# A change to a kernel

A Trainium2 kernel in raw Bass. Each change is traced through the code before it is run; then its result is given, and at the end why.

## The inputs

The reference program's inputs, by name, type and shape:

~~~text
x: float32 [4, 512, 256]
cond_1024: float32 [4, 256]
L0_cond_adaln_mamba_w: float32 [256, 768]
L0_cond_adaln_mamba_b: float32 [768]
L0_cond_adaln_mlp_w: float32 [256, 768]
L0_cond_adaln_mlp_b: float32 [768]
L0_cond_mlp_w1: float32 [256, 512]
L0_cond_mlp_w2: float32 [256, 512]
L0_cond_mlp_w3: float32 [512, 256]
L0_cond_fwd_in_w: float32 [256, 1024]
L0_cond_fwd_xproj_w: float32 [512, 640]
L0_cond_fwd_dt_bias: float32 [512]
L0_cond_fwd_A_log: float32 [512, 64]
L0_cond_fwd_D: float32 [512]
L0_cond_fwd_out_w: float32 [512, 256]
L0_cond_bwd_in_w: float32 [256, 1024]
L0_cond_bwd_xproj_w: float32 [512, 640]
L0_cond_bwd_dt_bias: float32 [512]
L0_cond_bwd_A_log: float32 [512, 64]
L0_cond_bwd_D: float32 [512]
L0_cond_bwd_out_w: float32 [512, 256]
L1_cond_mat_qkv_w: float32 [768, 256]
L1_cond_q_bias: float32 [256]
L1_cond_v_bias: float32 [256]
L1_cond_scale_mul: float32 [1, 16, 1, 1]
L1_cond_proj_w: float32 [256, 256]
L1_cond_proj_b: float32 [256]
L1_cond_ada_w: float32 [1536, 256]
L1_cond_ada_b: float32 [1536]
L1_cond_fc1_w: float32 [1024, 256]
L1_cond_fc1_b: float32 [1024]
L1_cond_fc2_w: float32 [256, 1024]
L1_cond_fc2_b: float32 [256]
~~~

## The kernel

This version passes the check below. Parts that the changes do not touch are left out, as marked.

~~~python
from contextlib import ExitStack
import concourse.bass as bass
from concourse import mybir
F32 = mybir.dt.float32
BF16 = mybir.dt.bfloat16
ALU = mybir.AluOpType
ACT = mybir.ActivationFunctionType
AX = mybir.AxisListType
P = 128
B = 4
L = 512
D = 256
DI = 512
NS = 64
HID = 512
FF = 1024
H = 16
HD = D // H
TT = L // P
KD = D // P
KI = DI // P
KH = HID // P
KF = FF // P
# ... lines 24 to 26 left out
STEPS = TT * NG
# ... lines 28 to 38 left out
PAIR = 2
PAIRS = KI // PAIR
ROWS = 4
TURNS = NS // ROWS
HALF = ROWS // 2
SLOTS = 2
BATCH_ROWS = 2 * NS
# ... lines 46 to 51 stand in the diff
INFLOW_BANKS = 2
GUEST_BANK = 2
SUM_LAG = KI + 2
# ... lines 55 to 76 left out
EPS_MAMBA = 1e-5
EPS_LN = 1e-6
EPS_NORM = 1e-12
MAX_SCALE_MUL = 4.605170185988092
SHIFT, SCALE = 0, 1
GATE_MAMBA, GATE_MLP, GAMMA1, GAMMA2 = range(4)
Q_BIAS, V_BIAS, PROJ_B, FC2_B = range(4)
# ... lines 84 to 106 left out
def build(nc, inp, out):
    ctx = ExitStack()
    with ctx:
        def sb(name, shape, dtype=F32):
            return ctx.enter_context(nc.sbuf_tensor(name, shape, dtype))
        def sem(name):
            return ctx.enter_context(nc.semaphore(name))
        ident = sb("ident", [P, P])
# ... lines 115 to 118 left out
        gate = sb("gate", [P, 4, D])
        minus_half = sb("minus_half", [P, 1])
        in_w = sb("in_w", [P, KD, 2 * DI])
        fc1_w = in_w
        xproj_w = sb("xproj_w", [P, KI, DI + 2 * NS])
        fc2_w = xproj_w[:].rearrange("p k n -> p (k n)")[:, 0:KF * D].rearrange("p (k d) -> p k d", d=D)
# ... lines 125 to 131 left out
        out_w = sb("out_w", [P, 2, KI, D])
        w3 = sb("w3", [P, KH, D])
        qkv_w = sb("qkv_w", [P, KD, 3 * D])
        row_b = sb("row_b", [P, 4, D])
# ... lines 136 to 138 left out
        proj_w = sb("proj_w", [P, KD, D])
        fc1_b = sb("fc1_b", [P, KF])
        x_in = sb("x_in", [P, TT, D])
        x_ahead = sb("x_ahead", [P, TT, D])
        stats = sb("stats", [P, TT, 6])
        mean_var = sb("mean_var", [P, TT, 2])
        var_eps = sb("var_eps", [P, TT])
        std = sb("std", [P, TT])
        rstd = sb("rstd", [P, TT])
        x_norm = sb("x_norm", [P, TT, D])
        h_ssm = sb("h_ssm", [P, KD, L])
        xs = sb("xs", [P, KI, L])
        silu_z = sb("silu_z", [P, 2, TT, DI])
        dt = sb("dt", [P, 2, KI, L])
        part = sb("part", [P, KI, L])
        dtx = part
        x_ssm, x_mlp = [part[:, 2 * i:2 * i + 2, :].rearrange("p r l -> p (r l)").rearrange("p (t d) -> p t d", d=D) for i in range(2)]
        x_att = x_ssm
# ... lines 157 to 159 left out
        inflow_tok = sb("inflow_tok", [P, SLOTS, TT - 1, DI])
        y_gated = sb("y_gated", [P, 2, KI, L])
        decay = sb("decay", [P, SLOTS * KI, L])
        states = sb("states", [P, SLOTS * KI, L])
        c_rows = sb("c_rows", [P, 2, HALF, L])
        c_spill = nc.dram_tensor("c_spill", [2 * B, TURNS, 2, HALF * L], F32).ap()
# ... lines 166 to 172 stand in the diff
        gate_all = decay[:].rearrange("p k l -> p (k l)").rearrange("p (b g d) -> p b g d", b=B, g=4)
# ... lines 174 to 179 stand in the diff
        qk_sq = state[:, :, :]
        v_ones = silu_z[:, 1, :, :].rearrange("p k (h e) -> p k h e", e=LANE)
# ... lines 182 to 191 left out
        o_rows = state[:, 0:2, :].rearrange("p r l -> p (r l)").rearrange("p (t d) -> p t d", d=D)
        o_t = state[:, 2:2 + KD, :]
        silu_a = state
        ab = after_inflow[:, 0:KH, :]
        gelu_h = y_gated[:, :, :, :].rearrange("p a k l -> p (a k) l")
        banks = [ctx.enter_context(nc.psum_tensor(f"bank{i}", [P, 512], F32))[:] for i in range(8)]
        guest = banks[GUEST_BANK:GUEST_BANK + 2]
        first_loaded = sem("first_loaded")
        ssm_loaded = sem("ssm_loaded")
        rest_loaded = sem("rest_loaded")
        x_loaded = sem("x_loaded")
        ahead_loaded = sem("ahead_loaded")
        gate_loaded = sem("gate_loaded")
        gate_spilled = sem("gate_spilled")
        fc2_loaded = sem("fc2_loaded")
# ... lines 207 to 227 left out
        ln_stat = sem("ln_stat")
        ln_aggr = sem("ln_aggr")
        ln_var = sem("ln_var")
# ... lines 231 to 250 left out
        c_loaded = [sem("c_loaded_first"), sem("c_loaded_second")]
# ... lines 252 to 260 left out
        dtx_tok_ready = sem("dtx_tok_ready")
# ... lines 262 to 265 left out
        scanned = sem("scanned")
        weighed = sem("weighed")
# ... lines 268 to 277 stand in the diff
        mlp_ready = sem("mlp_ready")
        qkv_mm = sem("qkv_mm")
        q_ready = sem("q_ready")
        k_ready = sem("k_ready")
        v_ready = sem("v_ready")
        sq_ready = sem("sq_ready")
# ... lines 284 to 304 left out
        o_t_ready = sem("o_t_ready")
        pads_zero = sem("pads_zero")
        fc1_mm = sem("fc1_mm")
        fc1_ready = sem("fc1_ready")
        FIRST = ["cond", "mod_w", "mod_b", "gate_w", "gate_b"]
        SSM = ["dt_b", "a_log", "d_skip", "out_w"]
        REST = ["w3", "qkv_w", "row_b", "scale_mul", "proj_w", "fc1_b"]
        home = dict(cond=cond[:], mod_w=mod_w, mod_b=mod_b[:], gate_w=gate_w, gate_b=gate_b, dt_b=dt_b[:], a_log=a_log[:],
                    d_skip=d_skip[:], out_w=out_w[:], w3=w3[:], qkv_w=qkv_w[:], row_b=row_b[:], scale_mul=scale_mul[:],
                    proj_w=proj_w[:], fc1_b=fc1_b[:])
        ROW_INPUTS = ("gate_b", "row_b", "scale_mul")
        def load(eng, name, signal):
            src = inp[name].partition_broadcast(P) if name in ROW_INPUTS else inp[name]
            if name == "scale_mul":
                src = inp[name][0, :].partition_broadcast(P)
            eng.dma_start(home[name], src).then_inc(signal, 16)
        RES = 4
        x_of = [x_in, x_ssm, x_mlp, x_att, x_out]
# ... lines 323 to 339 left out
        def _(sp):
# ... lines 341 to 355 left out
            def spread_rows(b, r):
                n, m, half = b * 2 + r // NS, r % NS // ROWS, r % ROWS // HALF
# ... lines 358 to 376 left out
            sp.wait_ge(b_tok_mm, 1)
            for kc in range(KI):
                load_xproj(1, kc)
            def batch(b, last):
                for r in range(0, BATCH_ROWS, HALF):
                    d, at = r // NS, r % NS
                    if at == 0:
                        sp.wait_ge(c_spilled, (b * 2 + d + 1) * 16)
                    spread_rows(b, r)
                    if d == 0 and at == 2:
                        sp.dma_start(x_in[:], x_rows[b]).then_inc(x_loaded, 16)
                    if d == 0 and at == 4 and not last:
                        sp.dma_start(x_ahead[:], x_rows[b + 1]).then_inc(ahead_loaded, 16)
# ... lines 390 to 395 stand in the diff
                        sp.wait_ge(in_mm, (b * 2 + d + 2) * 2 * KI)
                    if at in (24, 26):
                        if d == 0 and not last:
                            load_in(0, (at - 24) // HALF)
                        elif (d == 0) == last:
                            load_fc1((at - 24) // HALF)
                    if at == 54 and (d == 0 or not last):
                        sp.wait_ge(b_tok_mm, b * 2 + d + 2)
# ... lines 404 to 407 left out
                sp.wait_ge(mlp_mm, (b + 1) * 2 * KH)
                sp.dma_start(fc2_w, inp["fc2_w"]).then_inc(fc2_loaded, 16)
                if not last:
                    sp.wait_ge(lanes_turned, (b + 1) * NG)
                    sp.wait_ge(fc1_mm, (b + 1) * KF)
                    for kc in range(KD):
                        load_in(1, kc)
# ... lines 415 to 421 stand in the diff
            sp.wait_ge(out_stored, 16 * (B + 1))
        @block.gpsimd
        def _(pool):
            pool.memset(ident[:], 0.0).then_inc(ident_zero, 1)
            pool.wait_ge(ident_zero, 1)
            pool.affine_select(out=ident[:], in_=ident[:], compare_op=ALU.not_equal, fill=1.0, base=0,
# ... lines 428 to 430 left out
            for d in range(2):
                for k in range(KI):
                    pool.tensor_scalar(d_diag[:, d, k, :], ident[:], d_skip[:, d, k:k + 1], None,
                                       ALU.mult).then_inc(diag_ready, 1)
# ... lines 435 to 437 left out
            pool.sem_inc(weighed, WEIGH_CREDIT)
            def prepare(n, d, s):
                if s in DTX_AT:
                    k = DTX_AT.index(s)
                    pool.wait_ge(dt_ready, n * KI + k + 1)
                    pool.tensor_tensor(dtx[:, k, :], dt[:, d, k, :], xs[:, k, :], ALU.mult).then_inc(dtx_ready, 1)
            def look_ahead(b, s):
                if s == AHEAD_POWER_AT:
                    pool.wait_ge(ahead_var, b + 1)
                    pool.tensor_tensor(rstd[:], var_eps[:], minus_half[:].to_broadcast([P, TT]), ALU.pow).then_inc(ahead_power, 1)
# ... lines 448 to 454 stand in the diff
                    pool.tensor_tensor(pair, pair, c_row, ALU.mult).then_inc(weighed, 1)
            for s in range(NS):
                look_ahead(0, s)
            for s in range(NS):
                prepare(0, 0, s)
            def batch(b, last):
                for r in range(BATCH_ROWS):
                    d, s = r // NS, r % NS
                    weigh(b, r)
                    if d == 0 or not last:
# ... lines 465 to 480 stand in the diff
        def _(act):
            act.wait_ge(first_loaded, 16 * len(FIRST))
# ... lines 483 to 487 left out
            def ln(b, i):
                n = (b * 3 + i - 1) * TT
                def shift(t):
                    act.wait_ge(ln_turned, n + t + 1)
                    for f in range(KD):
                        act.activation(h_t[:, f, t * P:(t + 1) * P], banks[LN_BANK + t % 2][:, f * P:(f + 1) * P], ACT.Identity,
                                       bias=mod[:, i, SHIFT, f, b:b + 1], scale=mod[:, i, SCALE, f, b:b + 1]).then_inc(ln_ready, 1)
                for t in range(TT):
                    act.wait_ge(ln_var, n + t + 1)
# ... lines 497 to 503 stand in the diff
            def prepare(n, d, s):
                if s in TANH_AT:
                    m = TANH_AT.index(s)
                    if m == 0:
                        act.preload_act_table_set("exp_and_others")
                    act.wait_ge(in_mm, n * 2 * KI + m + 1)
                    if m >= KI:
                        act.wait_ge(in_ready, n * 2 * KI + m - KI + 1)
                    act.activation(part[:, m % KI, :], guest[m % 2], ACT.Tanh).then_inc(tanh_ready, 1)
                if s in DT_EXP_AT:
                    k = DT_EXP_AT.index(s)
                    if k == 0:
                        act.preload_act_table_set("natural_log_exp_and_others")
                    act.wait_ge(dt_capped, n * KI + k + 1)
                    act.activation(part[:, k, :], part[:, k, :], ACT.Exp).then_inc(dt_exp, 1)
                if s in DT_LOG_AT:
                    k = DT_LOG_AT.index(s)
                    act.wait_ge(dt_exp, n * KI + k + 1)
                    act.activation(part[:, k, :], part[:, k, :], ACT.Ln, bias=1.0).then_inc(dt_log, 1)
                if s == B_COPY_AT:
                    act.wait_ge(b_tok_mm, n + 1)
                    act.activation(b_tok[:, d, :, :].rearrange("p t s -> p (t s)"), guest[1][:, 0:TT * NS],
                                   ACT.Copy).then_inc(b_tok_ready, 1)
                if s in DTX_COPY_AT:
                    k = DTX_COPY_AT.index(s)
                    act.wait_ge(dtx_turned, n * KI + k + 1)
                    act.activation(dtx_tok[:, d, :, k * P:(k + 1) * P], guest[k % 2].rearrange("p (t c) -> p t c", c=P),
                                   ACT.Copy).then_inc(dtx_tok_ready, 1)
# ... lines 532 to 558 left out
            def batch(b, last):
                for r in range(BATCH_ROWS):
                    d, s = r // NS, r % NS
# ... lines 562 to 564 left out
                    if d == 0 or not last:
                        prepare(b * 2 + d + 1, 1 - d, s)
# ... lines 567 to 577 stand in the diff
                    act.activation(silu_a[:, m, :], banks[m], ACT.Silu).then_inc(mlp_silu, 1)
                ln(b, 2)
                def root(t):
                    act.wait_ge(norm_sq_ready, b * TT + t + 1)
# ... lines 582 to 588 stand in the diff
                for i in range(1, 2 * NG):
                    g = i // 2
                    act.wait_ge(qk_turned, b * 2 * NG + i + 1)
                    to = k_t[:, g, :] if i % 2 else q_t[:, g, :]
                    act.activation(to, banks[TURN_BANK + i % 2], ACT.Copy).then_inc(qk_t_ready, 1)
                def lanes(g):
                    act.wait_ge(pv_mm, (b * NG + g + 1) * TT)
                    act.activation(o_lanes[:, g, :], banks[7], ACT.Copy).then_inc(lanes_ready, 1)
                act.wait_ge(q_max_turned, b * NG + 1)
                act.activation(q_t[:, 0, :], banks[7], ACT.Copy).then_inc(q_max_ready, 1)
                for v in range(UNITS):
                    g, at = v // STEPS, v % STEPS
# ... lines 601 to 604 left out
                                   scale=-1.0).then_inc(probs_t_ready, 1)
                    if g and at == HG - 1:
# ... lines 607 to 617 stand in the diff
        def _(pe):
            pe.wait_ge(ident_ready, 1)
            pe.wait_ge(first_loaded, 16 * len(FIRST))
            pe.wait_ge(cond_ready, 1)
            pe.sem_inc(inflow_turned, TILE_CREDIT)
            pe.sem_inc(summed, TILE_CREDIT)
            for i in range(4):
                c = cond if i < 2 else silu_cond
                for w in range(2):
                    for f in range(KD):
                        at = ((i * 2 + w) * KD + f) * B
# ... lines 629 to 647 left out
            def ln_turn(b, i, t):
                n = (b * 3 + i - 1) * TT + t
                pe.wait_ge(ln_norm, n + 1)
                if t > 1:
                    pe.wait_ge(ln_ready, (n - 1) * KD)
                for f in range(KD):
                    last = pe.transpose(banks[LN_BANK + t % 2][:, f * P:(f + 1) * P], x_norm[:, t, f * P:(f + 1) * P], ident[:])
                last.then_inc(ln_turned, 1)
            def ln_wait(b, i, t):
                pe.wait_ge(ln_ready, ((b * 3 + i - 1) * TT + t + 1) * KD)
            def ln(b, i):
# ... lines 659 to 671 stand in the diff
                        else:
                            pe.wait_ge(dtx_tok_ready, n * KI)
                    elif kc == 0:
                        pe.wait_ge(in_ready, n * 2 * KI + m - 1)
                    if m < KI:
# ... lines 677 to 698 stand in the diff
                                    pe.wait_ge(h_low_ready, ahead)
                            elif m == 1:
                                pe.wait_ge(c_t_ready, n + 1)
                                if ahead is not None:
# ... lines 703 to 712 stand in the diff
                        pe.wait_ge(dt_ready, n * KI + KI - 1)
                    for kc in range(KI):
                        last = pe.matmul(guest[1][:, t * NS:(t + 1) * NS], xs[:, kc, t * P:(t + 1) * P],
                                         xproj_w[:, kc, DI:DI + NS], start=(kc == 0), stop=(kc == KI - 1))
# ... lines 717 to 743 left out
            def turn_inflow(b, r, k):
# ... lines 745 to 748 left out
                pe.wait_ge(scanned, row * KI + k - INFLOW_BANKS + 1 + TILE_CREDIT)
                to = banks[k % INFLOW_BANKS]
                for t in range(TT - 1):
                    pe.transpose(to[:, t * P:(t + 1) * P], inflow_tok[:, r % SLOTS, t, k * P:(k + 1) * P], ident[:])
# ... lines 753 to 759 stand in the diff
                                     ident[:], is_transpose=True, start=False, stop=True, skip_group_check=True)
                last.then_inc(summed, 1)
            def skip_term(b, d, t):
                if d == 1:
                    pe.wait_ge(y_ready, b * 2 * TT + t + 1)
# ... lines 765 to 769 left out
            def scan_row(b, r, last):
                d, s = r // NS, r % NS
                for k in range(KI):
                    turn_inflow(b, r, k)
                    back = r * KI + k - SUM_LAG
                    if s == 1:
                        if d == 1 and k == 0:
                            sum_up(b, NS - 1, 2)
                            sum_up(b, NS - 1, 3)
                        skip_term(b, d, k)
                        if k == KI - 1:
                            sum_up(b, r - 1, 0)
# ... lines 782 to 829 stand in the diff
                for m in range(KH):
                    for w in range(2):
                        for kc in range(KD):
# ... lines 833 to 847 stand in the diff
                        pe.matmul(banks[QK_BANK + t % 2], h_t[:, kc, t * P:(t + 1) * P], qkv_w[:, kc, 0:2 * D],
                                  start=(kc == 0), stop=(kc == KD - 1))
# ... lines 850 to 855 stand in the diff
                            pe.wait_ge(qk_t_ready, b * (2 * NG - 1) + 2 * (g - 1) + i)
                        for t in range(TT):
                            pe.wait_ge(qk_unit, b * TT + t + 1)
                            last = pe.transpose(banks[TURN_BANK + i][:, t * P:(t + 1) * P], qk_pad[:, t, i * NG + g, :], ident[:])
# ... lines 860 to 952 left out
                slot_free(turn_slot(PERIODS))
                turn_lanes(NG - 1, turn_bank(PERIODS))
# ... lines 955 to 976 stand in the diff
        def _(dve):
            dve.wait_ge(first_loaded, 16 * len(FIRST))
            dve.wait_ge(mod_mm, 1)
            dve.tensor_tensor(mod[:].rearrange("p i w f b -> p (i w f) b"),
                              banks[0][:, 0:16 * B].rearrange("p (g b) -> p g b", b=B),
                              mod_b[:].rearrange("p i w f -> p (i w f)").unsqueeze(2).to_broadcast([P, 16, B]),
                              ALU.add).then_inc(mod_sum, 1)
            dve.wait_ge(mod_sum, 1)
            one_plus = mod[:, :, SCALE, :, :].rearrange("p i f b -> p i (f b)")
            dve.tensor_scalar(one_plus, one_plus, 1.0, None, ALU.add).then_inc(mod_ready, 1)
            dve.wait_ge(mod_ready, 1)
            ssm_mod = mod[:, 0, :, :, :].rearrange("p w f b -> p (w f b)")
            dve.tensor_scalar(ssm_mod, ssm_mod, 0.5, None, ALU.mult).then_inc(mod_ready, 1)
            for b in range(B):
                for g in range(4):
                    u = b * 4 + g
                    dve.wait_ge(gate_mm, u + 1)
                    dve.tensor_tensor(gate_all[:, b, g, :], banks[1 + u % 4][:, 0:D], gate_b[:, g, :],
                                      ALU.add).then_inc(gate_ready, 1)
            dve.wait_ge(a_exp_done, 1)
            dve.tensor_scalar(a_neg[:], a_exp[:], -1.0, None, ALU.mult).then_inc(a_ready, 1)
            dve.wait_ge(rest_loaded, 16 * len(REST))
            dve.tensor_scalar(scale_cap[:], scale_mul[:], MAX_SCALE_MUL, None, ALU.min).then_inc(cap_ready, 1)
            dve.wait_ge(gate_ready, 4 * B)
            dve.wait_ge(mod_ready, 2)
# ... lines 1002 to 1033 stand in the diff
                    dve.wait_ge(tanh_ready, n * 2 * KI + m + 1)
                    to = xs[:, m, :] if m < KI else silu_z[:, d, m - KI, :]
                    dve.scalar_tensor_tensor(to, part[:, m % KI, :], 1.0, guest[m % 2], ALU.add, ALU.mult).then_inc(in_ready, 1)
                if s == C_COPY_AT:
                    dve.wait_ge(c_mm, n + 1)
                    dve.tensor_copy(c_t[:], guest[0][0:NS, :]).then_inc(c_t_ready, 1)
                if s in DT_CAP_AT:
                    k = DT_CAP_AT.index(s)
                    dve.wait_ge(dt_mm, n * KI + k + 1)
                    dve.tensor_scalar(part[:, k, :], guest[(k + 1) % 2], dt_b[:, d, k:k + 1], DT_CAP,
                                      ALU.add, ALU.min).then_inc(dt_capped, 1)
                if s in DT_READY_AT:
                    k = DT_READY_AT.index(s)
                    dve.wait_ge(dt_log, n * KI + k + 1)
                    dve.scalar_tensor_tensor(dt[:, d, k, :], guest[(k + 1) % 2], dt_b[:, d, k:k + 1], part[:, k, :],
                                             ALU.add, ALU.max).then_inc(dt_ready, 1)
# ... lines 1050 to 1091 left out
            def batch(b, last):
                for r in range(BATCH_ROWS):
                    d, s = r // NS, r % NS
                    scan_row(b, r, range(0, PAIR))
                    if d == 0 or not last:
# ... lines 1097 to 1100 left out
                        prepare(b * 2 + d + 1, 1 - d, s)
                    if d == 0 and not last:
                        look_ahead(b + 1, s)
# ... lines 1104 to 1122 stand in the diff
                    dve.tensor_reduce(norm_sq[:, t, :], qk_sq[:, t, :].rearrange("p (h e) -> p h e", e=HD), AX.X,
                                      ALU.add).then_inc(norm_sq_ready, 1)
                def unit(t):
# ... lines 1126 to 1130 left out
                    dve.tensor_tensor(norm_inv[:, t, :], norm_inv[:, t, :], qk_scale[:], ALU.mult).then_inc(qk_inv_ready, 1)
                    dve.wait_ge(qk_inv_ready, b * TT + t + 1)
                    pad = qk_pad[:, t, :, :].rearrange("p g (h e) -> p (g h) e", e=LANE)
                    dve.tensor_tensor(pad[:, :, 0:HD], qk[:, t, :].rearrange("p (h e) -> p h e", e=HD),
                                      norm_inv[:, t, :].unsqueeze(2).to_broadcast([P, 2 * H, HD]),
                                      ALU.mult).then_inc(qk_unit, 1)
# ... lines 1137 to 1159 left out
                def divide(g, at):
# ... lines 1161 to 1164 left out
                    dve.tensor_tensor(o_rows[:, :, g * HG * HD:(g + 1) * HG * HD].rearrange("p t (i e) -> p t i e", e=HD),
                                      o[:, :, :, 0:HD], sum_inv[:, g % 2, :, :].unsqueeze(3).to_broadcast([P, TT, HG, HD]),
                                      ALU.mult).then_inc(o_ready, 1)
                for u in range(LEAD):
                    least(u)
                for j in range(PERIODS):
# ... lines 1171 to 1175 left out
                        dve.wait_ge(q_max_turned, b * NG + g + 1)
                        dve.tensor_copy(q_t[:, g, :], turn_bank(j)).then_inc(q_max_ready, 1)
                    if j in LANES_PERIOD:
# ... lines 1179 to 1188 stand in the diff
    import numpy as np
    import concourse.bacc as bacc
# ... lines 1191 to 1238 left out
~~~

## The check

Each version is built for the chip and then run in the instruction-level simulator with its race detector on. The run must end, and the outputs must be finite and agree with the reference within bounds. A version can fail by a data race, a semaphore race, a deadlock, NaN or inf, wrong values, a read of memory that it has not written, or a refusal by the build. The simulator fills memory that was never written with NaN and refuses most reads of bytes that still belong to an earlier tile.

## Change 1, to the kernel above

~~~diff
--- before.py
+++ after.py
@@ -46,6 +46,9 @@
 TILE_CREDIT = SLOTS * KI
 WEIGH_CREDIT = HALF * PAIRS + 1
 LN_BANK = 6
+O_BANK = 4
+Y_TURN_AT = (61, 62)
+WARM = 5
 QK_BANK = 4
 TURN_BANK = 6
 LATE_TURN_AT = {1: 1, 4: 2, 7: 3}
@@ -166,7 +169,7 @@
         gate_spill = nc.dram_tensor("gate_spill", [B, 4 * D], F32).ap()
         state = states[:, 0:KI, :]
         y_tok = y_gated[:, :, :, :].rearrange("p a k l -> p a (k l)").rearrange("p a (t c) -> p a t c", c=DI)
-        y_chan = states[:, :, :].rearrange("p (a k) l -> p a k l", a=2)
+        y_chan = [part, states[:, KI:2 * KI, :]]
         mod_w = y_gated[:, :, :, :].rearrange("p a k l -> p (a k l)").rearrange("p (k i w d) -> p k i w d", k=KD, i=4, w=2)
         gate_w = state.rearrange("p k l -> p (k l)").rearrange("p (k g d) -> p k g d", k=KD, g=4)
         gate_b = c_rows[:, 0, :, :].rearrange("p a (g d) -> p (a g) d", d=D)
@@ -174,6 +177,8 @@
         b_tok = sb("b_tok", [P, 2, TT, NS])
         b_diag = sb("b_diag", [P, SLOTS, P])
         gated = x_norm
+        proj_g = x_in[:, 0:KD, :]
+        bias_g = x_in[0:1, KD:KD + 2, :]
         after_inflow = inflow_tok[:].rearrange("p a t c -> p (a t) c")
         qk = after_inflow[:, 0:TT, :]
         h_t = after_inflow[:, TT:TT + KD, :]
@@ -268,10 +273,17 @@
         summed = sem("summed")
         y_ready = sem("y_ready")
         y_turned = sem("y_turned")
-        y_chan_act = sem("y_chan_act")
-        y_chan_dve = sem("y_chan_dve")
+        y_low_ready = sem("y_low_ready")
+        y_high_ready = sem("y_high_ready")
+        y_low_turned = sem("y_low_turned")
+        weighed_last = sem("weighed_last")
         res_mm = sem("res_mm")
         res_gated = sem("res_gated")
+        res_copied = sem("res_copied")
+        w3_loaded = sem("w3_loaded")
+        w3_gated = sem("w3_gated")
+        proj_gated = sem("proj_gated")
+        fc2_gated = sem("fc2_gated")
         res_ready = sem("res_ready")
         mlp_mm = sem("mlp_mm")
         mlp_silu = sem("mlp_silu")
@@ -390,6 +402,8 @@
                     if d == 0 and at == 6:
                         sp.dma_start(gate[:].rearrange("p g d -> p (g d)"),
                                      gate_spill[b:b + 1, :].rearrange("b d -> (b d)").partition_broadcast(P)).then_inc(gate_loaded, 16)
+                    if d == 0 and at == 40 and b:
+                        load(sp, "w3", w3_loaded)
                     if at == 30 and (d == 0 or not last):
                         spill(b * 2 + d + 1)
                     if at == 24 and (d == 0 or not last):
@@ -415,7 +429,7 @@
                     sp.wait_ge(res_mm, (b + 1) * RES * TT)
                     for kc in range(KI):
                         load_xproj(1, kc)
-                sp.wait_ge(res_ready, (b + 1) * RES * TT)
+                sp.wait_ge(res_copied, (b + 1) * 3 * TT)
                 sp.dma_start(out_rows[b], x_out[:]).then_inc(out_stored, 16)
             for b in range(B):
                 batch(b, b == B - 1)
@@ -448,7 +462,7 @@
             def weigh(b, r):
                 pool.wait_ge(c_loaded[r % ROWS // HALF], (b * 2 * TURNS + r // ROWS + 1) * 16)
                 c_row = c_rows[:, r % ROWS // HALF, r % HALF, :].unsqueeze(1).to_broadcast([P, PAIR, L])
-                for h in range(PAIRS):
+                for h in range(PAIRS if r < BATCH_ROWS - 1 else PAIRS - 1):
                     at = r % SLOTS * KI + h * PAIR
                     pair = states[:, at:at + PAIR, :]
                     pool.wait_ge(scanned, (b * BATCH_ROWS + r) * KI + (h + 1) * PAIR + TILE_CREDIT)
@@ -465,16 +479,28 @@
                         prepare(b * 2 + d + 1, 1 - d, s)
                     if d == 0 and not last:
                         look_ahead(b + 1, s)
+                pool.wait_ge(weighed_last, (b + 1) * PAIR)
+                pool.wait_ge(weighed, (b + 1) * BATCH_ROWS * PAIRS - 1 + WEIGH_CREDIT)
+                pool.sem_inc(weighed, 1)
+                pool.wait_ge(gate_loaded, (b + 1) * 16)
+                pool.wait_ge(rest_loaded, 16 * len(REST))
+                pool.wait_ge(w3_loaded, b * 16)
+                pool.tensor_tensor(w3[:], w3[:], gate[:, GATE_MLP, :].unsqueeze(1).to_broadcast([P, KH, D]),
+                                   ALU.mult).then_inc(w3_gated, 1)
                 pool.wait_ge(y_ready, (b + 1) * 2 * TT)
                 pool.memset(qk_pad[:], 0.0).then_inc(pads_zero, 1)
                 pool.wait_ge(pads_zero, b + 1)
                 key_lanes = qk_pad[:, :, NG:2 * NG, :].rearrange("p t g (h e) -> p t (g h) e", e=LANE)
                 pool.memset(key_lanes[:, :, :, HD:HD + 1], -1.0).then_inc(pads_ready, 1)
                 pool.memset(v_ones, 1.0).then_inc(ones_ready, 1)
-                for t in range(TT):
-                    pool.wait_ge(q_ready, b * TT + t + 1)
-                    pool.wait_ge(k_ready, b * TT + t + 1)
-                    pool.tensor_tensor(qk_sq[:, t, :], qk[:, t, :], qk[:, t, :], ALU.mult).then_inc(sq_ready, 1)
+                pool.wait_ge(res_ready, (b + 1) * TT)
+                pool.tensor_tensor(proj_g, proj_w[:], gate[:, GAMMA1, :].unsqueeze(1).to_broadcast([P, KD, D]),
+                                   ALU.mult).then_inc(proj_gated, 1)
+                for i, (g, bias) in enumerate([(GAMMA1, PROJ_B), (GAMMA2, FC2_B)]):
+                    pool.tensor_tensor(bias_g[:, i, :], row_b[0:1, bias, :], gate[0:1, g, :], ALU.mult).then_inc(proj_gated, 1)
+                pool.wait_ge(fc2_loaded, (b + 1) * 16)
+                pool.tensor_tensor(fc2_w, fc2_w, gate[:, GAMMA2, :].unsqueeze(1).to_broadcast([P, KF, D]),
+                                   ALU.mult).then_inc(fc2_gated, 1)
             for b in range(B):
                 batch(b, b == B - 1)
         @block.scalar
@@ -497,7 +523,12 @@
                     act.activation(std[:, t:t + 1], var_eps[:, t:t + 1], ACT.Sqrt).then_inc(ln_std, 1)
                     if t:
                         shift(t - 1)
+                        copy_rows(b, i - 1, t - 1)
                 shift(TT - 1)
+                copy_rows(b, i - 1, TT - 1)
+            def copy_rows(b, i, t):
+                if i:
+                    act.activation(x_of[i + 1][:, t, :], banks[t][:, 0:D], ACT.Copy).then_inc(res_copied, 1)
             act.wait_ge(mod_ready, 2)
             act.wait_ge(gate_ready, 4 * B)
             act.wait_ge(a_ready, 1)
@@ -567,11 +598,12 @@
                     if d == 0 and not last:
                         look_ahead(b + 1, s)
                 for k in range(KI):
-                    act.wait_ge(y_turned, b * 2 * KI + k + 1)
-                    act.activation(y_chan[:, 0, k, :], banks[k], ACT.Copy).then_inc(y_chan_act, 1)
-                for k in range(KI // 2):
-                    act.wait_ge(y_turned, b * 2 * KI + KI + k + 1)
-                    act.activation(y_chan[:, 1, k, :], banks[KI + k], ACT.Copy).then_inc(y_chan_act, 1)
+                    act.wait_ge(y_low_turned, b * KI + k + 1)
+                    act.activation(y_chan[0][:, k, :], guest[k % 2], ACT.Copy).then_inc(y_low_ready, 1)
+                for t in range(TT):
+                    act.wait_ge(y_turned, b * TT + t + 1)
+                    act.activation(y_chan[1][:, :, t * P:(t + 1) * P], banks[KI + t].rearrange("p (k c) -> p k c", c=P),
+                                   ACT.Copy).then_inc(y_high_ready, 1)
                 ln(b, 1)
                 for m in range(KH):
                     act.wait_ge(mlp_mm, (b * KH + m) * 2 + 1)
@@ -582,7 +614,9 @@
                     act.activation(norm[:, t, :], norm_sq[:, t, :], ACT.Sqrt).then_inc(norm_ready, 1)
                 for t in range(TT):
                     act.wait_ge(q_ready, b * TT + t + 1)
-                    act.activation(qk[:, t, D:2 * D], banks[QK_BANK + t % 2][:, D:2 * D], ACT.Copy).then_inc(k_ready, 1)
+                    act.activation(qk[:, t, D:2 * D], banks[QK_BANK + t % 2][:, D:2 * D], ACT.Copy)
+                    act.activation(qk_sq[:, t, D:2 * D], banks[QK_BANK + t % 2][:, D:2 * D], ACT.Square).then_inc(k_ready, 1)
+                    act.activation(qk_sq[:, t, 0:D], qk[:, t, 0:D], ACT.Square).then_inc(sq_ready, 1)
                     if t:
                         root(t - 1)
                 root(TT - 1)
@@ -607,11 +641,14 @@
                         lanes(g - 1)
                 lanes(NG - 1)
                 act.wait_ge(o_turned, b + 1)
-                act.activation(o_t[:, 1, :], banks[1], ACT.Copy).then_inc(o_t_ready, 1)
+                act.activation(o_t[:, 1, :], banks[O_BANK + 1], ACT.Copy).then_inc(o_t_ready, 1)
                 ln(b, 3)
                 for m in range(KF):
                     act.wait_ge(fc1_mm, b * KF + m + 1)
-                    act.activation(gelu_h[:, m, :], banks[m], ACT.Gelu, bias=fc1_b[:, m:m + 1]).then_inc(fc1_ready, 1)
+                    act.activation(gelu_h[:, m, :], banks[(m + KH) % KF], ACT.Gelu, bias=fc1_b[:, m:m + 1]).then_inc(fc1_ready, 1)
+                for t in range(TT):
+                    act.wait_ge(res_mm, (b * RES + 3) * TT + t + 1)
+                    copy_rows(b, 3, t)
             for b in range(B):
                 batch(b, b == B - 1)
         @block.tensor
@@ -659,13 +696,21 @@
                 for t in range(TT):
                     ln_turn(b, i, t)
                 ln_wait(b, i, TT - 1)
-            def prepare(n, d, s, ahead=None, first=False):
+            def halves(to, lhs, rhs, h, start, stop):
+                out = None
+                for half in h:
+                    c = slice(half * L // 2, (half + 1) * L // 2)
+                    out = pe.matmul(to[:, c], lhs, rhs[:, c], start=start and half == 0, stop=stop, skip_group_check=True)
+                return out
+            def prepare(n, d, s, h=(0, 1), ahead=None, first=False):
                 if s in IN_AT:
                     at = IN_AT.index(s)
                     m, kc = at // KD, at % KD
-                    if at == 0:
+                    if at == 0 and 0 in h:
                         pe.wait_ge(in_loaded, 16 * KD * (n + 1))
-                    if kc == 0 and m < 2:
+                    if 0 not in h:
+                        pass
+                    elif kc == 0 and m < 2:
                         if first:
                             pe.wait_ge(h_low_ready, 1)
                             pe.wait_ge(h_high_ready, 1)
@@ -677,22 +722,21 @@
                         lhs, rhs = in_w[:, kc, m * P:(m + 1) * P], h_ssm[:, kc, :]
                     else:
                         lhs, rhs = h_ssm[:, kc, (m - KI) * P:(m - KI + 1) * P], in_w[:, kc, DI:2 * DI]
-                    last = pe.matmul(guest[m % 2], lhs, rhs, start=(kc == 0), stop=(kc == KD - 1))
-                    if kc == KD - 1:
+                    last = halves(guest[m % 2], lhs, rhs, h, kc == 0, kc == KD - 1)
+                    if kc == KD - 1 and 1 in h:
                         last.then_inc(in_mm, 1)
                 if s in C_AT:
                     kc = C_AT.index(s)
-                    if kc == 0:
+                    if kc == 0 and 0 in h:
                         pe.wait_ge(xproj_loaded, 16 * KI * (n + 1))
                         pe.wait_ge(in_ready, n * 2 * KI + 2 * KI - 1)
-                    last = pe.matmul(guest[0][0:NS, :], xproj_w[:, kc, DI + NS:DI + 2 * NS], xs[:, kc, :],
-                                     start=(kc == 0), stop=(kc == KI - 1))
-                    if kc == KI - 1:
+                    last = halves(guest[0][0:NS, :], xproj_w[:, kc, DI + NS:DI + 2 * NS], xs[:, kc, :], h, kc == 0, kc == KI - 1)
+                    if kc == KI - 1 and 1 in h:
                         last.then_inc(c_mm, 1)
                 for m in range(KI):
                     if s in DT_AT[m]:
                         kc = DT_AT[m].index(s)
-                        if kc == 0:
+                        if kc == 0 and 0 in h:
                             if m == 0:
                                 pe.wait_ge(in_ready, (n + 1) * 2 * KI)
                                 if ahead is not None:
@@ -703,10 +747,12 @@
                                     pe.wait_ge(h_high_ready, ahead)
                             else:
                                 pe.wait_ge(dt_ready, n * KI + m - 1)
-                        last = pe.matmul(guest[(m + 1) % 2], xproj_w[:, kc, m * P:(m + 1) * P], xs[:, kc, :],
-                                         start=(kc == 0), stop=(kc == KI - 1))
-                        if kc == KI - 1:
+                        last = halves(guest[(m + 1) % 2], xproj_w[:, kc, m * P:(m + 1) * P], xs[:, kc, :], h, kc == 0,
+                                      kc == KI - 1)
+                        if kc == KI - 1 and 1 in h:
                             last.then_inc(dt_mm, 1)
+                if 0 not in h:
+                    return
                 if s in B_TOK_AT:
                     t = B_TOK_AT.index(s)
                     if t == 0:
@@ -753,7 +799,9 @@
                 pe.matmul(to[:, (TT - 1) * P:TT * P], dtx_tok[:, d, TT - 1, k * P:(k + 1) * P],
                           b_diag[:, r % SLOTS, :], start=True, stop=True).then_inc(inflow_turned, 1)
             def sum_up(b, r, k):
-                if k % PAIR == 0:
+                if r == BATCH_ROWS - 1 and k >= PAIR:
+                    pe.wait_ge(weighed_last, b * PAIR + k - PAIR + 1)
+                elif k % PAIR == 0:
                     pe.wait_ge(weighed, (b * BATCH_ROWS + r) * PAIRS + k // PAIR + 1 + WEIGH_CREDIT)
                 for t in range(TT):
                     last = pe.matmul(banks[KI + t][:, k * P:(k + 1) * P], states[:, r % SLOTS * KI + k, t * P:(t + 1) * P],
@@ -782,48 +830,70 @@
                             sum_up(b, r - 1, 1)
                     elif back >= 0:
                         sum_up(b, back // KI, back % KI)
+                    if k % 2 and (d == 0 or not last):
+                        prepare(b * 2 + d + 1, 1 - d, s, (k // 2,), b + 2 if d == 0 and not last else None)
+                    if d == 1 and s in Y_TURN_AT and k == 1:
+                        turn_low(b, Y_TURN_AT.index(s))
                     if k == 1:
-                        if d == 0 or not last:
-                            prepare(b * 2 + d + 1, 1 - d, s, b + 2 if d == 0 and not last else None)
                         if d == 0 and not last:
                             look_ahead(b + 1, s, b * 2 + 1)
-            def residual_tile(t, lhs, rhs, steps, bias=None):
-                to = banks[t][:, 0:D]
+            def turn_low(b, k):
+                if k < 2:
+                    pe.wait_ge(dtx_tok_ready, (b * 2 + (2 if b == B - 1 else 3)) * KI)
+                else:
+                    pe.wait_ge(y_low_ready, b * KI + k - 1)
+                for t in range(TT):
+                    last = pe.transpose(guest[k % 2][:, t * P:(t + 1) * P], y_tok[:, 0, t, k * P:(k + 1) * P], ident[:])
+                last.then_inc(y_low_turned, 1)
+            def project(d, t):
+                for k in range(KI):
+                    last = pe.matmul(banks[t][:, 0:D], y_chan[d][:, k, t * P:(t + 1) * P], out_w[:, d, k, :],
+                                     start=(d == 0 and k == 0), stop=(d == 1 and k == KI - 1))
+                if d == 1:
+                    last.then_inc(res_mm, 1)
+            def turn_high(b, t):
+                pe.wait_ge(y_ready, (b * 2 + 1) * TT + t + 1)
+                for k in range(KI):
+                    last = pe.transpose(banks[KI + t][:, k * P:(k + 1) * P], y_tok[:, 1, t, k * P:(k + 1) * P], ident[:])
+                last.then_inc(y_turned, 1)
+            def add_rows(t, x, bias=None):
+                pe.matmul(banks[t][:, 0:D], ident[:], x[:, t, :], start=True, stop=False)
                 if bias is not None:
-                    pe.matmul(to, ident[0:1, 0:1].to_broadcast([1, P]), row_b[0:1, bias, :], start=True, stop=False)
+                    pe.matmul(banks[t][:, 0:D], ident[0:1, 0:1].to_broadcast([1, P]), bias_g[:, bias, :], start=False, stop=False)
+            def residual_tile(t, lhs, rhs, steps):
                 for c in range(steps):
-                    last = pe.matmul(to, lhs(c, t), rhs(c), start=(c == 0 and bias is None), stop=(c == steps - 1))
+                    last = pe.matmul(banks[t][:, 0:D], lhs(c, t), rhs(c), start=False, stop=(c == steps - 1))
                 last.then_inc(res_mm, 1)
             for at in range(NS):
                 look_ahead(0, at, None)
             for at in range(NS):
                 prepare(0, 0, at, first=True)
             def batch(b, last):
-                pe.wait_ge(res_gated, b * RES * TT)
+                pe.wait_ge(res_copied, b * 3 * TT)
                 for r in range(BATCH_ROWS):
                     scan_row(b, r, last)
-                for back in range(BATCH_ROWS * KI - SUM_LAG, BATCH_ROWS * KI):
-                    sum_up(b, back // KI, back % KI)
-                pe.wait_ge(dtx_tok_ready, (b * 2 + (2 if last else 3)) * KI)
-                for d in range(2):
-                    if d == 1:
-                        pe.wait_ge(y_ready, (b * 2 + 2) * TT)
-                    for k in range(KI):
-                        for t in range(TT):
-                            last = pe.transpose(banks[d * KI + k][:, t * P:(t + 1) * P], y_tok[:, d, t, k * P:(k + 1) * P], ident[:])
-                        last.then_inc(y_turned, 1)
-                pe.wait_ge(y_chan_act, b * 6 + KI)
-                for k in range(KI):
-                    for t in range(TT):
-                        pe.matmul(banks[t][:, 0:D], y_chan[:, 0, k, t * P:(t + 1) * P], out_w[:, 0, k, :],
-                                  start=(k == 0), stop=False)
-                pe.wait_ge(y_chan_act, b * 6 + KI + KI // 2)
-                pe.wait_ge(y_chan_dve, (b + 1) * (KI // 2))
-                for t in range(TT):
-                    for k in range(KI):
-                        last = pe.matmul(banks[t][:, 0:D], y_chan[:, 1, k, t * P:(t + 1) * P], out_w[:, 1, k, :],
-                                         start=False, stop=(k == KI - 1))
-                    last.then_inc(res_mm, 1)
+                r = BATCH_ROWS - 1
+                turn_low(b, 2)
+                turn_low(b, 3)
+                sum_up(b, r - 1, 2)
+                sum_up(b, r - 1, 3)
+                pe.wait_ge(scanned, ((b + 1) * BATCH_ROWS - 1) * KI + 3 + TILE_CREDIT)
+                pe.wait_ge(y_low_ready, (b + 1) * KI)
+                project(0, 0)
+                sum_up(b, r, 0)
+                sum_up(b, r, 1)
+                sum_up(b, r, 2)
+                sum_up(b, r, 3)
+                project(0, 1)
+                turn_high(b, 0)
+                project(0, 2)
+                turn_high(b, 1)
+                project(0, 3)
+                turn_high(b, 2)
+                turn_high(b, 3)
+                for t in range(TT):
+                    pe.wait_ge(y_high_ready, b * TT + t + 1)
+                    project(1, t)
                 ln(b, 1)
                 pe.wait_ge(rest_loaded, 16 * len(REST))
                 pe.wait_ge(w12_loaded, 32 * (b + 1))
@@ -833,15 +903,19 @@
                             last = pe.matmul(banks[m + w * KH], w12[:, w, kc, m * P:(m + 1) * P], h_t[:, kc, :],
                                              start=(kc == 0), stop=(kc == KD - 1))
                         last.then_inc(mlp_mm, 1)
+                pe.wait_ge(mlp_silu, (b + 1) * KH)
+                for t in range(TT):
+                    add_rows(t, x_ssm)
                 pe.wait_ge(mlp_ready, (b + 1) * KH)
+                pe.wait_ge(w3_gated, b + 1)
                 for t in range(TT):
                     if t == TT - 1:
                         ln_turn(b, 2, 0)
                     residual_tile(t, lambda c, t: ab[:, c, t * P:(t + 1) * P], lambda c: w3[:, c, :], KH)
-                for t in range(TT):
-                    if t + 1 < TT:
-                        ln_turn(b, 2, t + 1)
+                ln_turn(b, 2, 1)
+                for t in range(TT):
                     ln_wait(b, 2, t)
+                    pe.wait_ge(res_copied, b * 3 * TT + t + 1)
                     if t > 1:
                         pe.wait_ge(k_ready, b * TT + t - 1)
                     for kc in range(KD):
@@ -850,6 +924,11 @@
                     for kc in range(KD):
                         last = pe.matmul(banks[t][:, 0:D], h_t[:, kc, t * P:(t + 1) * P], qkv_w[:, kc, 2 * D:3 * D], start=(kc == 0), stop=(kc == KD - 1))
                     last.then_inc(qkv_mm, 1)
+                    if t == 0:
+                        ln_turn(b, 2, 2)
+                        ln_turn(b, 2, 3)
+                for w in range(WARM):
+                    pe.matmul(banks[TURN_BANK + 1], ident[:], qkv_w[:, w % KD, 0:2 * D], start=True, stop=True)
                 def turn_heads(g):
                     for i in range(2):
                         if g:
@@ -955,22 +1034,29 @@
                 pe.wait_ge(o_ready, (b + 1) * NG)
                 for t in range(TT):
                     for f in range(KD):
-                        last = pe.transpose(banks[f][:, t * P:(t + 1) * P], o_rows[:, t, f * P:(f + 1) * P], ident[:])
+                        last = pe.transpose(banks[O_BANK + f][:, t * P:(t + 1) * P], o_rows[:, t, f * P:(f + 1) * P], ident[:])
                 last.then_inc(o_turned, 1)
+                pe.wait_ge(proj_gated, (b + 1) * 3)
+                for t in range(TT):
+                    add_rows(t, x_mlp, 0)
                 pe.wait_ge(o_t_ready, (b + 1) * KD)
                 for t in range(TT):
-                    residual_tile(t, lambda c, t: o_t[:, c, t * P:(t + 1) * P], lambda c: proj_w[:, c, :], KD, PROJ_B)
+                    residual_tile(t, lambda c, t: o_t[:, c, t * P:(t + 1) * P], lambda c: proj_g[:, c, :], KD)
                 ln(b, 3)
                 pe.wait_ge(fc1_loaded, 16 * KD * (b + 1))
                 for m in range(KF):
+                    if m == KH:
+                        pe.wait_ge(res_copied, (b * 3 + 2) * TT)
                     for kc in range(KD):
-                        last = pe.matmul(banks[m], fc1_w[:, kc, m * P:(m + 1) * P], h_t[:, kc, :],
+                        last = pe.matmul(banks[(m + KH) % KF], fc1_w[:, kc, m * P:(m + 1) * P], h_t[:, kc, :],
                                          start=(kc == 0), stop=(kc == KD - 1))
                     last.then_inc(fc1_mm, 1)
-                pe.wait_ge(fc1_ready, (b + 1) * KF)
-                pe.wait_ge(fc2_loaded, 16 * (b + 1))
-                for t in range(TT):
-                    residual_tile(t, lambda c, t: gelu_h[:, c, t * P:(t + 1) * P], lambda c: fc2_w[:, c, :], KF, FC2_B)
+                for t in range(TT):
+                    pe.wait_ge(fc1_ready, b * KF + KH + t + 1)
+                    add_rows(t, x_att, 1)
+                pe.wait_ge(fc2_gated, b + 1)
+                for t in range(TT):
+                    residual_tile(t, lambda c, t: gelu_h[:, c, t * P:(t + 1) * P], lambda c: fc2_w[:, c, :], KF)
             for b in range(B):
                 batch(b, b == B - 1)
         @block.vector
@@ -1002,32 +1088,42 @@
             dve.wait_ge(q_scale_ready, 1)
             dve.wait_ge(sign_ready, 1)
             dve.sem_inc(scanned, TILE_CREDIT)
-            def residual(b, i, g, t):
-                n = (b * RES + i) * TT + t
-                dve.wait_ge(res_mm, n + 1)
-                dve.tensor_tensor(gated[:, t, :], banks[t][:, 0:D], gate[:, g, :], ALU.mult).then_inc(res_gated, 1)
-                dve.wait_ge(res_gated, n + 1)
-                dve.tensor_tensor(x_of[i + 1][:, t, :], x_of[i][:, t, :], gated[:, t, :], ALU.add).then_inc(res_ready, 1)
-            def normalise(b, i, t):
+            def spread(b, i, t, eps):
+                n = (b * 3 + i) * TT + t
+                dve.wait_ge(ln_stat, n + 1)
+                dve.bn_aggr(mean_var[:, t, :], stats[:, t, :]).then_inc(ln_aggr, 1)
+                dve.wait_ge(ln_aggr, n + 1)
+                dve.tensor_scalar(var_eps[:, t:t + 1], mean_var[:, t, 1:2], eps, None, ALU.add).then_inc(ln_var, 1)
+            def normalise(b, i, t, x):
                 n = (b * 3 + i) * TT + t
                 dve.wait_ge(ln_std, n + 1)
                 dve.reciprocal(rstd[:, t:t + 1], std[:, t:t + 1]).then_inc(ln_rstd, 1)
                 dve.wait_ge(ln_rstd, n + 1)
-                dve.tensor_scalar(x_norm[:, t, :], x_of[i + 1][:, t, :], mean_var[:, t, 0:1], rstd[:, t:t + 1],
+                dve.tensor_scalar(x_norm[:, t, :], x, mean_var[:, t, 0:1], rstd[:, t:t + 1],
                                   ALU.subtract, ALU.mult).then_inc(ln_norm, 1)
-            def residual_ln(b, i, g, eps):
-                for t in range(TT):
-                    n = (b * 3 + i) * TT + t
-                    residual(b, i, g, t)
-                    dve.wait_ge(res_ready, (b * RES + i) * TT + t + 1)
-                    dve.bn_stats(stats[:, t, :], x_of[i + 1][:, t, :]).then_inc(ln_stat, 1)
+            def gated_ln(b, g, eps):
+                for t in range(TT):
+                    n = b * TT + t
+                    dve.wait_ge(res_mm, b * RES * TT + t + 1)
+                    dve.tensor_tensor(gated[:, t, :], banks[t][:, 0:D], gate[:, g, :], ALU.mult).then_inc(res_gated, 1)
                     if t:
-                        normalise(b, i, t - 1)
-                    dve.wait_ge(ln_stat, n + 1)
-                    dve.bn_aggr(mean_var[:, t, :], stats[:, t, :]).then_inc(ln_aggr, 1)
-                    dve.wait_ge(ln_aggr, n + 1)
-                    dve.tensor_scalar(var_eps[:, t:t + 1], mean_var[:, t, 1:2], eps, None, ALU.add).then_inc(ln_var, 1)
-                normalise(b, i, TT - 1)
+                        spread(b, 0, t - 1, eps)
+                    dve.wait_ge(res_gated, n + 1)
+                    dve.tensor_tensor(x_ssm[:, t, :], x_in[:, t, :], gated[:, t, :], ALU.add).then_inc(res_ready, 1)
+                    if t:
+                        normalise(b, 0, t - 1, x_ssm[:, t - 1, :])
+                    dve.wait_ge(res_ready, n + 1)
+                    dve.bn_stats(stats[:, t, :], x_ssm[:, t, :]).then_inc(ln_stat, 1)
+                spread(b, 0, TT - 1, eps)
+                normalise(b, 0, TT - 1, x_ssm[:, TT - 1, :])
+            def summed_ln(b, i, eps):
+                for t in range(TT):
+                    dve.wait_ge(res_mm, (b * RES + i) * TT + t + 1)
+                    dve.bn_stats(stats[:, t, :], banks[t][:, 0:D]).then_inc(ln_stat, 1)
+                    if t:
+                        normalise(b, i, t - 1, banks[t - 1][:, 0:D])
+                    spread(b, i, t, eps)
+                normalise(b, i, TT - 1, banks[TT - 1][:, 0:D])
             def prepare(n, d, s):
                 if s in TANH_AT:
                     m = TANH_AT.index(s)
@@ -1104,19 +1200,22 @@
                     scan_row(b, r, range(PAIR, KI))
                     if d == 1 and s == 0:
                         gate_rows(b, 0)
+                r = BATCH_ROWS - 1
+                dve.wait_ge(c_loaded[r % ROWS // HALF], (b + 1) * 2 * TURNS * 16)
+                dve.wait_ge(scanned, (b + 1) * BATCH_ROWS * KI + TILE_CREDIT)
+                for k in range(PAIR, KI):
+                    tile = states[:, r % SLOTS * KI + k, :]
+                    dve.tensor_tensor(tile, tile, c_rows[:, r % ROWS // HALF, r % HALF, :], ALU.mult).then_inc(weighed_last, 1)
                 gate_rows(b, 1)
                 dve.wait_ge(x_loaded, (b + 1) * 16)
                 dve.wait_ge(gate_loaded, (b + 1) * 16)
-                for k in range(KI // 2, KI):
-                    dve.wait_ge(y_turned, b * 2 * KI + KI + k + 1)
-                    dve.tensor_copy(y_chan[:, 1, k, :], banks[KI + k]).then_inc(y_chan_dve, 1)
-                residual_ln(b, 0, GATE_MAMBA, EPS_MAMBA)
+                gated_ln(b, GATE_MAMBA, EPS_MAMBA)
                 dve.wait_ge(out_stored, 16 * (b + 1))
                 for m in range(KH):
                     dve.wait_ge(mlp_silu, b * KH + m + 1)
                     dve.wait_ge(mlp_mm, (b * KH + m + 1) * 2)
                     dve.tensor_tensor(ab[:, m, :], banks[4 + m], silu_a[:, m, :], ALU.mult).then_inc(mlp_ready, 1)
-                residual_ln(b, 1, GATE_MLP, EPS_LN)
+                summed_ln(b, 1, EPS_LN)
                 dve.wait_ge(ones_ready, b + 1)
                 def sum_squares(t):
                     dve.wait_ge(sq_ready, b * TT + t + 1)
@@ -1179,10 +1278,8 @@
                         divide(LANES_PERIOD[j], turn_bank(j))
                 divide(NG - 1, turn_bank(PERIODS))
                 dve.wait_ge(o_turned, b + 1)
-                dve.tensor_copy(o_t[:, 0, :], banks[0]).then_inc(o_t_ready, 1)
-                residual_ln(b, 2, GAMMA1, EPS_LN)
-                for t in range(TT):
-                    residual(b, 3, GAMMA2, t)
+                dve.tensor_copy(o_t[:, 0, :], banks[O_BANK]).then_inc(o_t_ready, 1)
+                summed_ln(b, 2, EPS_LN)
             for b in range(B):
                 batch(b, b == B - 1)
 def kernel(**inputs):
~~~

### Trace

1. The diff, in order.
   - Constants: `O_BANK`, `Y_TURN_AT`, `WARM`.
   - Buffers: `y_chan` becomes `part` and states slot 1; `proj_g` and `bias_g` alias `x_in`.
   - Semaphores: two out, nine in.
   - SP: reloads `w3`; the output store waits `res_copied`.
   - Pool: drops the last pair of row 127, gates `w3`, `proj_w`, the two biases and `fc2_w`; its `qk_sq` loop goes.
   - ACT: `copy_rows`, new y copies, squares, gelu bank rotation, final copies.
   - PE: `halves`, `turn_low`, `turn_high`, `project`, `add_rows`, warm matmuls, o turns in banks 4 and 5.
   - DVE: `gated_ln`, `summed_ln`, weighing of tiles 2 and 3 of row 127.

2. Does `part` still hold live dtx when ACT writes `y_chan[0]`? `turn_low` k=0,1 waits `dtx_tok_ready` at (2b+3)·4, or (2b+2)·4 in the last batch, so every dtx tile has been turned and copied out. The same wait frees guest banks 2 and 3. For k=2 the wait is `y_low_ready` ≥ 4b+1, for k=3 ≥ 4b+2, so each guest bank has been read. The positions of the dtx copies are left out; whether all precede row 61 is not visible.

3. `y_tok[:, 0]` at s=61: `skip_term` at d=1, s=1 already made PE wait for all four low `y_ready` values. It is written in time.

4. Row tail. SUM_LAG is 6; row 127, k=3 gives back = 508+3−6 = 505, row 126 tile 1. Remaining are 506 to 511: row 126 tiles 2,3 and row 127 tiles 0 to 3. All six appear once.

5. Counting `weighed`: Pool gives 255 per batch, waits `weighed_last` at 2(b+1), waits for its own 256(b+1)−1+5, then adds 1. `sum_up(127, 0)` waits (128b+127)·2+1+5 = 256b+260, Pool's real increment. Tiles 2 and 3 wait `weighed_last` at 2b+1 and 2b+2. DVE waits `c_loaded[1]` at 32(b+1)·16, equal to Pool's own formula for row 127. The increments are serial, so no wait has two sources, and the bulk increment covers DVE's read of `c_rows`.

6. Could `project(0, t)` write a bank still being read? Bank 0 was last scanned for row 127 tile 2; the wait is (128(b+1)−1)·4+3+credit, exactly that. Bank 1 needs tile 3: `sum_up(b, r, 3)` comes before `project(0, 1)` and its `weighed_last` follows DVE's wait on the whole scan. Banks 2 and 3 are covered by `y_low_ready` ≥ 4(b+1).

7. `turn_high(t)` overwrites bank 4+t after `y_ready` (2b+1)·4+t+1, the form of signal `skip_term` uses before reusing these sums. ACT then writes states slot 1, whose last readers are the row 127 sums, earlier in PE order. The Trainium skill's TensorE page has matmuls complete in program order, so `y_turned` covers them. `project(1, t)` waits `y_high_ready`. DVE's write of `x_ssm` into `part` waits `res_mm`, behind all of `project(0, ·)`.

8. Halved prepare: half 0 issues at k=1, half 1 at k=3. On the first kc, half 0 has start and half 1 does not. By the Trainium skill's PSUM page, start clears the bits of the whole 2 KiB bank on the 32-partition quadrants the matmul writes, the same for both halves, so half 1 overwrites and later kc add. Could k=3 close a cycle? `turn_inflow` k=3 waits for tile k=1 (row·4+2), which DVE scans before its prepare; `sum_up` there concerns row r−1. No cycle. `then_inc` fires only with half 1. Where `look_ahead` or B_TOK positions sit against the last half is left out.

9. `gated_ln`: t=0 gates, adds, bn_stats; t=1 gates, spreads tile 0, adds, normalises tile 0. ACT's root of tile 0 needs only `ln_var` n+1, and normalise waits `ln_std`. At t=3 the tail spreads and normalises tile 3. Progress holds, and `gated` aliasing `x_norm` is read before normalise overwrites it.

10. `summed_ln` reads PSUM in bn_stats and normalise, and ACT copies the same bank. Do ACT and DVE collide? `copy_rows(t−1)` follows `shift(t−1)`, which waits `ln_turned`; PE's turn waited `ln_norm`, so DVE has finished with that bank. Closed. `res_copied` grows 0+4+4+4 = 12 per batch: ln 1 copies nothing.

11. The qkv phase: v at bank t waits `res_copied` 12b+t+1. For t=0, ACT copies tile 0 after root 1 and shift 0, which need turns already issued. Turns 2 and 3 follow the t=0 matmuls and wait `ln_ready` of tiles 0 and 1. Warm matmuls hit bank 7 after `ln_wait(3)`, so its LN data was read.

12. The ACT copy into `qk` has no increment; the following Square carries `k_ready`. Is the copy covered? ScalarE is a strict FIFO, and later consumers wait a semaphore of a later ScalarE operation. The page speaks of issue, and less plainly of completion; this leaves a small race risk. `sq_ready` follows both squares in the same queue. ACT's write of `qk_sq` over `silu_a` follows `mlp_ready` through the residual.

13. Gating. `w3`: batch 0 from REST, later batches wait b·16; SP's reload comes after the previous `res_copied`, behind PE's reads. `proj_g` fills `x_in` rows 0,1 and `bias_g` rows 2,3 after `res_ready` 4(b+1), when DVE has read all of `x_in`; the next load of `x_in` is behind `res_copied`. `proj_gated` is three per batch. `fc2_w` is scaled after its load and PE waits `fc2_gated`. The gates match the old residuals: MLP, GAMMA1, GAMMA2.

14. `add_rows` opens each bank with start. For the MLP it waits `mlp_silu` so banks 0 to 3 are free; for fc2 it waits `fc1_ready` 8b+4+t+1, the gelu of m=4+t in bank t. fc1 m=4 waits `res_copied` 12b+8, the x_att copies. Banks 4 and 5, used for o, are released by `o_t_ready`; banks 6 and 7 by `ln_ready`. `residual_tile` accumulates with start false onto set bits.

15. Output: copies of tile 3 stage give `res_copied` 12(b+1), which SP awaits before the store and PE before the next batch. The old `out_stored` wait on DVE still precedes ACT's write through mlp_ready, PE and `res_mm`. The alias of `x_out` is left out.

16. Nothing failing was found. The riskiest new access is ACT's write of low y into `part` beside the next batch's dtx; the `dtx_tok_ready` wait in `turn_low` closes it. Residual doubt lies in hidden positions and the unsignalled ACT copy. The forecast is a pass.

Verdict before the run: it passes the check (chance of passing: 77 in 100).

### Result

The version passed the check.

## Why change 1 passed

A near version failed with a semaphore race:

~~~text
SemaphoreRace: Pool (I-1416) increments semaphore 169:weighed from 260 to 261 and is not ordered after PE (I-17432)'s wait for it >= 259, which can be met by Pool (I-1411) (incremented it to 259) and also by this update: on hardware the wait may pass after either.
~~~

From that version to this one:

~~~diff
--- before.py
+++ after.py
@@ -481,4 +481,5 @@
                         look_ahead(b + 1, s)
                 pool.wait_ge(weighed_last, (b + 1) * PAIR)
+                pool.wait_ge(weighed, (b + 1) * BATCH_ROWS * PAIRS - 1 + WEIGH_CREDIT)
                 pool.sem_inc(weighed, 1)
                 pool.wait_ge(gate_loaded, (b + 1) * 16)
~~~

The weakest place is the counted `weighed` after Pool skips the last pair of row 127. Pool makes 255 compute increments per batch, and `pool.sem_inc(weighed, 1)` supplies the 256th. `WEIGH_CREDIT` is 2·2+1 = 5, so batch 0 reaches 260 by compute and 261 by the `sem_inc`.

The near version held the `sem_inc` back only by `weighed_last`, which DVE raises. Nothing made Pool's own last multiplies complete first. The Trainium skill's PSUM page states the rule: a sequencer instruction such as a semaphore op waits for earlier instructions to be dispatched, not completed.

The message fits. PE's wait for 259 is `sum_up(b, 126, 2)`: 252+1+1+5. I-1411, which takes the count to 259, is then likely row 126's second multiply. I-1416, 260 to 261, is the bare `sem_inc`. Fired early, it could bring the count to 259 while row 126's second pair was unfinished.

The added `pool.wait_ge(weighed, (b + 1) * BATCH_ROWS * PAIRS - 1 + WEIGH_CREDIT)` is 260 in batch 0, reached only when all 255 multiplies have completed. The extra increment can then meet no wait of 260 or less. That single line is the printed difference between the two versions.

The trace in hindsight. The forecast was right. Step 5 decided it: it counted 255 increments, the wait on 256(b+1)−1+5 and the single later addition, and matched PE's 256b+260 to a real multiply. It did not spell out that the wait is needed because the `sem_inc` does not wait for Pool's multiplies to finish. Steps 2, 8 and 15 leaned on left-out lines: the dtx copy positions, the B_TOK and `look_ahead` positions, and the `x_out` alias. The pass settles those for the checker, and also step 12's unsignalled ACT copy; it settles none of them for the chip (not run).

To carry over. To carry over: when a bare `sem_inc` on an engine's queue replaces a compute increment on a counted semaphore, check that a wait on that same semaphore's full prior count precedes it (or, where that engine's own compute made the count, an explicit drain of the engine), or that it is ordered after every wait it could meet, since a wait on another engine's signal need not cover the engine's own unfinished work.
